# A change to a kernel

A Trainium2 kernel in raw Bass. Each change is traced through the code before it is run; then its result is given, and at the end why.

## The inputs

From the reference program:

~~~python
kernel_name = 'mk_flamingo_gated_d1_seqx_r4_4a5adc'
~~~

The reference program's inputs, by name, type and shape:

~~~text
x: float32 [32, 128, 1024]
ctx_4096: float32 [32, 128, 1024]
g_xattn: float32 [1]
g_ffn: float32 [1]
L0_xattn_Wq: float32 [1024, 1024]
L0_xattn_bq: float32 [1024]
L0_xattn_Wk: float32 [1024, 256]
L0_xattn_bk: float32 [256]
L0_xattn_Wv: float32 [1024, 256]
L0_xattn_bv: float32 [256]
L0_xattn_Wo: float32 [1024, 1024]
L0_xattn_bo: float32 [1024]
L0_ffn_weight: float32 [1024, 1024]
L0_ffn_bias: float32 [1024]
L0_ffn_lora_A: float32 [3, 16, 1024]
L0_ffn_lora_B: float32 [3, 1024, 16]
L0_ffn_lora_start_indices: int32 [4]
~~~

## The kernel

This version passes the check below. Parts that the changes do not touch are left out, as marked.

~~~python
from contextlib import ExitStack
import concourse.bass as bass
from concourse import mybir
F32 = mybir.dt.float32
F32R = mybir.dt.float32r
I32 = mybir.dt.int32
ALU = mybir.AluOpType
ACT = mybir.ActivationFunctionType
AX_X = mybir.AxisListType.X
P = 128
BATCHES = 32
PAIRS = BATCHES // 2
EMBED = 1024
KC = EMBED // P
NUM_KV = 8
GROUPS = 4
DH = 32
KVD = NUM_KV * DH
HALF = EMBED // 2
UNITS = 8
SCALE = float(DH) ** -0.5
EPS = 1e-5
ADAPTERS = 3
RANK = 16
LR = ADAPTERS * RANK
LO_ROW = 64
STACK = LO_ROW + LR
DMA = 16
HOMES = 200 * 1024
TERMS = 3
BLOCKS_FROM = 11
# ... lines 32 to 44 stand in the diff
S_ROWS = 3 * DH
class Step:
    def __init__(self, offset, loop=0, per=1):
        self.n = loop * per + offset
        self.offset, self.loop, self.per = offset, loop, per
    def __add__(self, k):
        return Step(self.offset + k, self.loop, self.per)
    def const(self):
        return isinstance(self.n, int)
    def within(self, count):
        return not self.const() or 0 <= self.n < count
    def at(self, n):
        return self.const() and self.n == n
    def slot(self, k):
        return self.n % k if self.const() else self.offset % k
    def uses(self, k):
        return self.n // k if self.const() else self.loop * (self.per // k) + self.offset // k
def need(engine, semaphore, count):
    if not isinstance(count, int) or count > 0:
        engine.wait_ge(semaphore, count)
def unit_of(a, s):
    return (a, s) if s >= 0 else (a + (-1), s + UNITS)
# ... lines 67 to 70 left out
class Memory:
    def __init__(self, nc, ctx):
        def sb(name, shape, dt=F32):
            return ctx.enter_context(nc.sbuf_tensor(name, shape, dt))
        def sem(name):
            return ctx.enter_context(nc.semaphore(name))
        def pair(name, shape, dt=F32):
            return [sb(f"{name}{i}", shape, dt) for i in range(2)]
        def hi_lo(name, shape):
            return [sb(f"{name}_{t}", shape, F32R) for t in ("hi", "lo")]
        self.sem = sem
        start, size = nc.bump_sbuf(HOMES)
        def home(name, shape, dt, offset):
            assert 0 <= offset < size - start
            return nc.alloc_sbuf_tensor_at(name, shape, dt, offset=start + offset)
        KB = 1024
        halves = [(60, 76), (92, 108)]
        self.wq = [[home(f"wq{h}_{t}", [P, KC, HALF], F32R, halves[h][i] * KB) for i, t in enumerate(("hi", "lo"))]
                   for h in range(2)]
        self.wkv = [home(f"wkv_{t}", [P, KC, 2 * KVD], F32R, (124 + 16 * i) * KB) for i, t in enumerate(("hi", "lo"))]
        self.wq_raw = [home(f"wq{h}_raw", [P, KC, HALF], F32, halves[h][1] * KB) for h in range(2)]
        self.wkv_raw = home("wkv_raw", [P, KC, 2 * KVD], F32, 140 * KB)
        self.wos = [[t[:, :, :] for t in self.wkv], [t[:, :, :] for t in self.wq[0]]]
# ... lines 94 to 107 stand in the diff
        self.cT_raw = home("cT_raw", [P, KC, 2, P], F32, 8 * KB)
        self.lb_raw = home("lb_raw", [P, EMBED], F32, 28 * KB)
        self.cT, self.xT = ([home(f"{n}_{t}", [P, KC, 2, P], F32R, (at + 8 * i) * KB) for i, t in enumerate(("hi", "lo"))]
                            for n, at in (("cT", 0), ("xT", 16)))
        self.probs = [home(f"probs{i}", [P, GROUPS, P], F32, 2 * i * KB) for i in range(4)]
        self.probsT = [home(f"probsT{i}", [P, GROUPS, P], F32, (8 + 2 * i) * KB) for i in range(4)]
        self.x1_out = [home(f"x1_out{i}", [P, EMBED], F32, (16 + 4 * i) * KB) for i in range(2)]
        self.x2_full = [home(f"x2_full{i}", [P, KC, P], F32, (8 + 4 * i) * KB) for i in range(2)]
        self.out_sb = self.x1_out
        self.lb_hi, self.lb_lo = (home(f"lb_{t}", [P, EMBED], F32R, (24 + 4 * i) * KB) for i, t in enumerate(("hi", "lo")))
        self.x_nat = [home(f"x_nat{i}", [P, EMBED], F32, (32 + 4 * i) * KB) for i in range(2)]
        self.atT = [home(f"atT_{t}", [P, KC, P], F32R, (32 + 4 * i) * KB) for i, t in enumerate(("hi", "lo"))]
        self.parts = [home(f"parts{i}", [P, HALF], F32, (32 + 2 * i) * KB) for i in range(4)]
        self.k_stack = [home(f"k_stack{i}", [P, 4, 2, P], F32R, (40 + 4 * i) * KB) for i in range(2)]
        self.k_out = [home(f"k_out_{t}", [P, 2, 2, P], F32R, (44 + 2 * i) * KB) for i, t in enumerate(("hi", "lo"))]
        self.ones = home("ones", [P, P], F32, 40 * KB)
        self.diagonals = [home(f"diagonals{i}", [P, 2, P], F32, (41 + i) * KB) for i in range(2)]
        self.raw_x = [home(f"raw_x{i}", [P, EMBED], F32, (48 + 4 * i) * KB) for i in range(2)]
        self.x1 = [home(f"x1_{i}", [P, EMBED], F32, (40 + 4 * i) * KB) for i in range(4)]
        self.bo_row = home("bo_row", [P, EMBED], F32, 56 * KB)
        self.x2_row = [home(f"x2_row{i}", [P, EMBED], F32, at * KB) for i, at in enumerate((56, 188))]
        self.q_ring = [[home(f"q_ring{i}_{t}", [P, 2, 2, P], F32R, (188 + 4 * i + 2 * j) * KB)
# ... lines 130 to 166 left out
class Signals:
    def __init__(self, sem):
# ... lines 169 to 193 left out
        self.x_biased, self.o_done, self.x1_ready = sem("x_biased"), sem("o_done"), sem("x1_ready")
# ... lines 195 to 200 left out
        self.lb_zeroed, self.lb_loaded, self.lb_hi, self.lb_lo = (
            sem(n) for n in ("lb_zeroed", "lb_loaded", "lb_hi_ready", "lb_lo_ready"))
# ... lines 203 to 206 left out
        self.x2_turned, self.x2_full, self.a_hi, self.a_lo, self.s_full, self.s_hi, self.s_lo = (
            sem(n) for n in ("x2_turned", "x2_full_ready", "a_hi", "a_lo", "s_full", "s_hi", "s_lo"))
        self.u_done, self.u_odd, self.u_sum, self.u_hi, self.u_lo = (
            sem(n) for n in ("u_done", "u_odd_ready", "u_sum_ready", "u_hi", "u_lo"))
        self.product, self.f_done = sem("product"), sem("f_done")
        self.copied, self.u2_ready, self.added = sem("part_copied"), sem("u2_ready"), sem("part_added")
# ... lines 213 to 231 left out
    with engine.Fori(0, 14) as loop:
        body(Step(2, loop, 2))
        body(Step(3, loop, 2))
    for n in range(30, BATCHES + 1):
        body(Step(n))
def feed_forward_loop(engine, body):
    body(Step(0))
    with engine.Fori(0, 7) as loop:
        body(Step(1, loop, 2))
        body(Step(2, loop, 2))
    body(Step(PAIRS - 1))
    body(Step(PAIRS))
LAST = Step(PAIRS - 1)
ALL_GROUPS = PAIRS * PAIR_GROUPS
KEYS_AND_VALUES_DONE = ALL_GROUPS - PAIR_GROUPS + FIRST_Q
def w_piece(m, w):
    k = 2 * (w % 4)
    if w < 8:
        return [t[:, k:k + 2, w // 4 * KVD:(w // 4 + 1) * KVD] for t in m.wkv + [m.wkv_raw]]
    h = w // 4 - 2
    return [t[:, k:k + 2, :] for t in m.wq[h] + [m.wq_raw[h]]]
# ... lines 253 to 259 stand in the diff
def wf_piece(m, o, h):
    return [t[:, 2 * h:2 * h + 2, :] for t in (*m.w_op[o], m.w_full[o])]
def wf_low(sems, o, h):
    n = WF_ORDER.index(o)
    return (sems[0], h + 1) if n == 0 else (sems[1], n) if h else (sems[0], n + 2)
BLOCK_LOADS = {(BLOCKS_FROM, 1): 0, (BLOCKS_FROM, 7): 1, (BLOCKS_FROM + 1, 1): 2, (BLOCKS_FROM + 1, 7): 3}
SUMS_MADE = {(BLOCKS_FROM + 1, 2): (S3, 0), (BLOCKS_FROM + 1, 3): (S3, 1), (BLOCKS_FROM + 1, 10): (S1, 0),
             (BLOCKS_FROM + 1, 11): (S1, 1), (BLOCKS_FROM + 2, 1): (S2, 0), (BLOCKS_FROM + 2, 2): (S2, 1),
             (BLOCKS_FROM + 2, 3): (A22, 0), (BLOCKS_FROM + 2, 10): (A22, 1)}
SUMS_STORED = {(BLOCKS_FROM + 2, 1): 0, (BLOCKS_FROM + 2, 7): 1, (BLOCKS_FROM + 3, 1): 2, (BLOCKS_FROM + 3, 7): 3}
def rows_of(t):
    return t.rearrange("p k t -> p (k t)")
def sync_program(nc, sp, m, g, args):
    wk_v, wv_v, wq_v, wo_v, wf_v = (args[n].rearrange("(k p) n -> p k n", p=P) for n in ("wk", "wv", "wq", "wo", "w_t"))
    def load_c(i, b):
        if not i.within(PAIRS):
            return
        src = args["ctx"][i.n * 2 + b]
        need(sp, g.projected, i.n * PAIR_GROUPS - PAIR_GROUPS + FIRST_Q)
        sp.dma_start(m.cT_raw[:, :, b, :], src.rearrange("p (k t) -> p k t", k=KC)).then_inc(g.c_loaded[b], DMA)
    def load_xt(i, b):
# ... lines 281 to 341 left out
    def load_wf(o):
        for h in range(2):
            if o in WF_SUMS:
                src = m.w_sums[o][:, 2 * h:2 * h + 2, :]
            else:
                k, n = WF_BLOCK[o][0] * KC // 2 + 2 * h, WF_BLOCK[o][1] * HALF
                src = wf_v[:, k:k + 2, n:n + HALF]
            sp.dma_start(wf_piece(m, o, h)[2], src).then_inc(g.wf_loaded[2 * o + h], DMA)
# ... lines 350 to 436 left out
    def attention(a):
# ... lines 438 to 450 left out
            store_q(LAST, 2)
            store_q(LAST, 3)
        else:
            store_x1(a + (-2))
            if not a.at(1):
                load_x_in(a)
        if not a.at(0):
            load_values(a + 1)
        if a.at(1):
            sp.dma_start(m.la[:, :, :], args["lora_a_t"].rearrange("(k p) r -> p k r", p=P)).then_inc(g.la_loaded, DMA)
        if a.at(BATCHES - 2):
            sp.wait_ge(g.lb_zeroed, 1)
            for rows, src in ((slice(0, LR), args["lora_b_t"]), (slice(LR, LR + 1), args["bias"].unsqueeze(0)),
                              (slice(LO_ROW, STACK), args["lora_b_t"])):
                sp.dma_start(m.lb_raw[rows, :], src).then_inc(g.lb_loaded, DMA)
            load_wf(A11)
        if a.at(BATCHES - 1):
            load_wf(A12)
            load_x1(Step(0), 0)
            load_wf(S1)
            load_x1(Step(0), 1)
# ... lines 472 to 479 stand in the diff
        load_q_stack(a + 2)
        if (a + 2).within(BATCHES):
            load_k_stack(a + 2)
    def store_out(i, k):
        if not i.within(PAIRS):
            return
        dst = args["out"][i.n * 2 + k]
        need(sp, g.out_ready, i.n * 4 + 2 + 2 * k)
        sp.dma_start(dst, m.out_sb[k][:, :]).then_inc(g.out_stored[k], DMA)
    def feed_forward(i):
        for k in range(2):
            store_out(i + (-1), k)
            load_x1(i + 1, k)
    load_c(Step(0), 0)
    load_w(0)
    load_c(Step(0), 1)
    for w in range(1, 4):
        load_w(w)
    for b in range(2):
        load_x_nat(Step(0), b)
    for w in range(4, 8):
# ... lines 501 to 527 left out
def tensor_program(nc, pe, m, g):
# ... lines 529 to 591 left out
    def out_projection(b, first, n):
        if not b.within(BATCHES):
            return
        for q in range(first, first + n):
# ... lines 596 to 600 left out
                if half == 0:
                    need(pe, g.x1_ready, b.n * 2 + h - 1)
            if b.at(0) and r % (2 * TERMS) == 0:
                pe.wait_ge(*by_turns(g.wo_lo, 4 * h + k // 2))
                if q == 0:
                    pe.wait_ge(g.drained, ALL_GROUPS)
            mm = nc.tensor.matmul(m.o_ps[h][:, :], m.atT[term // 2][:, k, :], m.wos[h][term % 2][:, k, :],
                                  start=(half == 0 and r == 0), stop=(half == 1 and r == GROUP_MM // 2 - 1))
            if half == 1 and r == GROUP_MM // 2 - 1:
                mm.then_inc(g.o_done, 1)
    def fill(a, s, part):
        if a.at(0):
            project(LAST, FIRST_Q + s, 12 * part, 12)
        else:
            out_projection(a + (-1), 6 * s + 3 * part, 3)
    def attention(a):
        for s in range(UNITS):
            scores(a, s)
            fill(a, s, 0)
            if s == 6:
                sum_values(a, 0)
# ... lines 622 to 629 stand in the diff
            return
        need(pe, g.x2_ready, i.n * 2 + b + 1)
        for f in range(2):
            if i.at(0) and b == 0:
                pe.wait_ge(g.probsT_ready[f], BATCHES * 4)
            need(pe, g.x2_full, i.n * 4 + 2 * b - 1 + f)
            need(pe, g.a_lo, i.n * 3 + (f - 1 if b == 0 else f + 1))
            for c in range(4):
                k = 4 * f + c
                mm = nc.tensor.transpose(m.turn_ps[f][:, c * P:(c + 1) * P], m.x2_row[b][:, k * P:(k + 1) * P], m.ident[:, :])
            mm.then_inc(g.x2_turned, 1)
    def lora_down(i, b):
        if not i.within(PAIRS):
            return
        if i.at(0) and b == 0:
            pe.wait_ge(g.la_loaded, DMA)
            pe.wait_ge(g.at_lo, 2 * BATCHES)
        need(pe, g.x2_full, i.n * 4 + 2 * b + 2)
        need(pe, g.u_lo, i.n * 2)
        for k in range(KC):
            row = LO_ROW * (k % 2)
# ... lines 651 to 653 left out
    def product(i, o):
        if not i.within(PAIRS):
            return
        ps = m.f_ps[PRODUCT_BANK[o]]
        if o in (A11, A12, A22):
            need(pe, g.a_lo, i.n * 3 + ON_TURN.index(o) + 1)
        else:
            need(pe, g.s_lo, i.n * 4 + SUMS.index(o) + 1)
        if o == A11:
            if i.at(0):
                pe.wait_ge(g.exp_done, BATCHES * UNITS)
            need(pe, g.out_ready, i.n * 4 - 3)
        if o == S1:
            need(pe, g.out_ready, i.n * 4 - 2)
        if o == S3:
            if i.at(0):
                pe.wait_ge(g.x1_ready, BATCHES * 2)
            need(pe, g.out_ready, i.n * 4 - 1)
        if o == S2:
            need(pe, g.u2_ready, i.n)
        if o in SECOND:
            need(pe, g.copied, i.n * 3 + SECOND.index(o) + 1)
        for r in range(PRODUCT_MM):
            k, term = divmod(r, TERMS)
            if i.at(0) and r % (2 * TERMS) == 0:
                pe.wait_ge(*wf_low(g.wf_lo, o, k // 2))
            mm = nc.tensor.matmul(ps[:, :], m.a_op[o][term // 2][:, k, :], m.w_op[o][term % 2][:, k, :],
                                  start=(r == 0), stop=(r == PRODUCT_MM - 1 and o not in SECOND))
        mm.then_inc(g.product, 1)
    def lora_up(i, q):
        if not i.within(PAIRS):
            return
        b, h = divmod(q, 2)
        ps = m.f_ps[BLOCK_BANK[q]]
        if i.at(0) and q == 0:
            pe.wait_ge(g.lb_lo, 1)
        need(pe, g.u_lo, i.n * 2 + b + 1)
        if q == 3:
            need(pe, g.out_ready, i.n * 4)
        cols = slice(h * HALF, (h + 1) * HALF)
        nc.tensor.matmul(ps[:, :], m.uT[b][:, :], m.lb_hi[:, cols], start=(q == 3), stop=False)
        nc.tensor.matmul(ps[:, :], m.uT[b][:, :], m.lb_lo[:, cols], start=False,
                         stop=True).then_inc(g.f_done, 1)
    def feed_forward(i):
        product(i, A11)
        lora_down(i, 0)
        lora_down(i, 1)
        product(i, S1)
        product(i, A12)
        lora_up(i, 0)
# ... lines 704 to 711 stand in the diff
        lora_up(i, 3)
    def spread_moments(b):
        if b == 0:
            pe.wait_ge(g.ones_ready, 1)
        pe.wait_ge(g.diagonals_ready, 2 * b + 2)
        nc.tensor.matmul(m.spread_ps[b][:, 0:2 * P], m.ones[:, :], m.diagonals[b][:, :, :].rearrange("p s t -> p (s t)"),
                         start=True, stop=True).then_inc(g.spread, 1)
    def projection(i, s):
        if i.at(0) and s in (2, 3):
            spread_moments(s - 2)
        project(i, s, 0, GROUP_MM)
    pe.wait_ge(g.ident_ready, 1)
    projection_loop(pe, projection)
    attention_loop(pe, attention)
    feed_forward_loop(pe, feed_forward)
def scalar_program(nc, act, m, g):
    def split_w(w):
        hi, _, raw = w_piece(m, w)
        act.wait_ge(g.w_loaded[w], DMA)
        nc.scalar.activation(hi, raw, ACT.Copy).then_inc(g.w_hi, 1)
    def split_wo(w):
        hi, _, raw = wo_piece(m, w)
        act.wait_ge(g.wo_loaded[w], DMA)
        nc.scalar.activation(hi, raw, ACT.Copy).then_inc(g.wo_hi, 1)
    def split_wf(o, h):
        hi, _, full = wf_piece(m, o, h)
        act.wait_ge(g.wf_loaded[2 * o + h], DMA)
        nc.scalar.activation(hi, full, ACT.Copy).then_inc(g.wf_hi, 1)
    def context_high(i, b):
# ... lines 741 to 744 left out
        nc.scalar.activation(m.cT[0][:, :, b, :], m.cT_raw[:, :, b, :], ACT.Copy).then_inc(g.c_hi, 1)
    def x_high(i, b):
        need(act, g.xn_ready, i.n * 2 + b + 1)
        need(act, g.projected, i.n * PAIR_GROUPS)
        nc.scalar.activation(m.xT[0][:, :, b, :], m.raw_x[b][:, :].rearrange("p (k t) -> p k t", k=KC),
                             ACT.Copy).then_inc(g.x_hi, 1)
# ... lines 751 to 792 left out
    def copy_probsT(b, s):
# ... lines 794 to 797 left out
        nc.scalar.activation(flat(m.probsT[s % 4][:, :, :]), m.turn_ps[s % 2][:, :], ACT.Copy).then_inc(g.probsT_ready[0], 1)
    def at_high(b, half):
        if not b.within(BATCHES):
            return
        need(act, g.values_summed, b.n * 2 + half + 1)
        need(act, g.o_done, b.n * 2 - 2 + half)
        nc.scalar.activation(flat(m.atT[0][:, 4 * half:4 * half + 4, :]), m.at_ps[:, :], ACT.Copy).then_inc(g.at_hi, 1)
    def attention(a):
        for s in range(UNITS):
            if a.at(0):
                drain_high(LAST, FIRST_Q + s - 1)
            if a.at(1) and s == 0:
                drain_high(LAST, PAIR_GROUPS - 1)
            exponentials(a, s)
            if s == 6:
                at_high(a, 0)
            if s == 2:
                at_high(a + (-1), 1)
            copy_probsT(*unit_of(a, s - 2))
            if a.at(0) and 2 <= s:
                split_wo(s - 2)
            if a.at(1) and s < 2:
                split_wo(6 + s)
# ... lines 821 to 831 stand in the diff
        need(act, g.u_done, i.n * 2 - 1 + b)
        need(act, g.s_full, i.n * 4)
        for f in range(2):
            need(act, g.x2_turned, i.n * 4 + 2 * b + f + 1)
            nc.scalar.activation(rows_of(m.x2_full[b][:, 4 * f:4 * f + 4, :]), m.turn_ps[f][:, :],
                                 ACT.Copy).then_inc(g.x2_full, 1)
            o = ((A11, A12), (None, A22))[b][f]
            if o is not None and o != A22:
                turned_high(i, o)
    def turned_high(i, o):
        if not i.within(PAIRS):
            return
        need(act, g.product, i.n * 7 - 7 + o + 1)
        nc.scalar.activation(rows_of(m.a_op[o][0][:, :, :]), m.turn_ps[int(o != A11)][:, :], ACT.Copy).then_inc(g.a_hi, 1)
    def sum_high(i, o):
        if not i.within(PAIRS):
            return
        need(act, g.s_full, i.n * 4 + SUMS.index(o) + 1)
        nc.scalar.activation(m.a_op[o][0][:, :, :], m.a_full[o][:, :, :], ACT.Copy).then_inc(g.s_hi, 1)
    def copy_part(i, o):
        if not i.within(PAIRS):
            return
        q = (A11, S1, S3).index(o)
        need(act, g.product, i.n * 7 + o + 1)
        if q == 0:
            if i.at(0):
                act.wait_ge(g.o_done, BATCHES * 2)
            need(act, g.u2_ready, i.n)
            need(act, g.added, i.n * 8 - 7)
        else:
            need(act, g.added, i.n * 8)
        nc.scalar.activation(m.parts[q][:, :], m.f_ps[PRODUCT_BANK[o]][:, :], ACT.Identity,
                             scale=m.tanhs[:, 1:2]).then_inc(g.copied, 1)
# ... lines 865 to 887 stand in the diff
            sum_high(i + 1, o)
    context_high(Step(0), 0)
    context_high(Step(0), 1)
    for w in range(8):
        split_w(w)
    drain_high(Step(0), 0)
    drain_high(Step(0), 1)
    split_w(8)
    x_high(Step(0), 0)
    split_w(9)
    x_high(Step(0), 1)
    for w in range(10, 16):
        split_w(w)
    projection_loop(act, projection)
    act.wait_ge(g.gates_loaded, 2 * DMA)
    nc.scalar.activation(m.tanhs[:, :], m.gates[:, :], ACT.Tanh).then_inc(g.gates_ready, 1)
    attention_loop(act, attention)
    feed_forward_loop(act, feed_forward)
def vector_program(nc, dve, m, g):
    def low_of(piece, sems, count):
        hi, lo, raw = piece
        nc.vector.tensor_tensor(lo, raw, hi, ALU.subtract).then_inc(sems[0], 1)
# ... lines 910 to 915 left out
    def wf_sum(o, h):
# ... lines 917 to 920 left out
        if o in (S2, A22):
            dve.wait_ge(g.wf_sum, 2 * (0 if o == S2 else 2) + h + 1)
        other = blocks[{S3: (0, 1), S1: (0, 0), S2: (1, 1), A22: (0, 0)}[o]]
        out = blocks[SUM_HOME[o]]
        nc.vector.tensor_tensor(out, out, other, ALU.add if o == S2 else ALU.subtract).then_inc(g.wf_sum, 1)
    def split_wf(o, h):
        hi, lo, full = wf_piece(m, o, h)
        dve.wait_ge(g.wf_hi, WF_ORDER.index(o) * 2 + h + 1)
        nc.vector.tensor_tensor(lo, full, hi, ALU.subtract).then_inc(g.wf_lo[0], 1)
    def x_low(i, b):
        need(dve, g.x_hi, i.n * 2 + b + 1)
        nc.vector.tensor_tensor(m.xT[1][:, :, b, :], m.raw_x[b][:, :].rearrange("p (k t) -> p k t", k=KC),
                                m.xT[0][:, :, b, :], ALU.subtract).then_inc(g.x_lo, 1)
    def drain_low(i, group):
# ... lines 935 to 954 left out
        nc.vector.scalar_tensor_tensor(out=lo, in0=ps, scalar=bias, in1=hi, op0=ALU.add,
                                       op1=ALU.subtract).then_inc(g.drained, 1)
# ... lines 957 to 972 left out
    def centre(i, b):
# ... lines 974 to 983 left out
        nc.vector.tensor_tensor(t, t, mean, ALU.subtract).then_inc(g.x_centred, 1)
# ... lines 985 to 1001 left out
        if i.at(0) and s in (3, 4):
# ... lines 1003 to 1068 left out
    def at_low(b, half):
# ... lines 1070 to 1073 left out
        nc.vector.tensor_tensor(lo, m.at_ps[:, :], hi, ALU.subtract).then_inc(g.at_lo, 1)
    def attended(b, h):
# ... lines 1076 to 1079 left out
        need(dve, g.o_done, b.n * 2 + h + 1)
# ... lines 1081 to 1084 left out
    def attention(a):
        for s in range(UNITS):
            maxima(a, s)
            inverse_sums(*unit_of(a, s - 1))
            if s == 0:
                attended(a + (-2), 1)
            if s == 6:
                attended(a + (-1), 0)
                at_low(a, 0)
            if s == 2:
                at_low(a + (-1), 1)
            copy_probsT(*unit_of(a, s - 2))
            if a.at(0):
                drain_low(LAST, FIRST_Q + s - 1)
                if s in (3, 5, 7):
                    split_wo(s - 3)
                if s == 1:
                    dve.wait_ge(g.gates_ready, 1)
                    dve.wait_ge(g.bo_loaded, DMA)
                    nc.vector.tensor_scalar(m.bo_row[:, :], m.bo_row[:, :], m.tanhs[:, 0:1], None,
                                            ALU.mult).then_inc(g.bo_scaled, 1)
            if a.at(1):
                if s == 0:
                    drain_low(LAST, PAIR_GROUPS - 1)
# ... lines 1109 to 1127 stand in the diff
            return
        if i.at(0) and b == 0:
            dve.wait_ge(g.x_biased, BATCHES)
        tile = 2 * i.slot(2) + b
        need(dve, g.x1_loaded[tile], i.uses(2) * DMA + DMA)
        for h in range(2):
            nc.vector.bn_stats(m.stats[b][:, h, :], m.x1[tile][:, h * HALF:(h + 1) * HALF]).then_inc(g.stats2, 1)
    def before_norm(i, b):
        if i.within(PAIRS):
            need(dve, g.stats2, i.n * 4 + 2 * b + 2)
    def norm(i, b):
        if not i.within(PAIRS):
            return
        x1 = m.x1[2 * i.slot(2) + b][:, :]
        nc.vector.bn_aggr(m.mean_var[b][:, :], flat(m.stats[b][:, :, :])).then_inc(g.mean2, 1)
        need(dve, g.mean2, i.n * 2 + b + 1)
        nc.vector.tensor_scalar(m.var_eps[b][:, :], m.mean_var[b][:, 1:2], EPS, None, ALU.add).then_inc(g.var2, 1)
        need(dve, g.rstd2, i.n * 2 + b + 1)
        need(dve, g.x2_turned, i.n * 4 - 2 + 2 * b)
        nc.vector.tensor_scalar(m.x2_row[b][:, :], x1, m.mean_var[b][:, 0:1], m.rstd[b][:, 0:1],
                                ALU.subtract, ALU.mult).then_inc(g.x2_ready, 1)
    def a_low(i, o):
        if not i.within(PAIRS):
            return
        need(dve, g.a_hi, i.n * 3 + ON_TURN.index(o) + 1)
        hi, lo = (rows_of(t[:, :, :]) for t in m.a_op[o])
        nc.vector.tensor_tensor(lo, m.turn_ps[int(o != A11)][:, :], hi, ALU.subtract).then_inc(g.a_lo, 1)
    def sum_low(i, o):
        if not i.within(PAIRS):
            return
        n = SUMS.index(o)
        need(dve, g.s_hi, i.n * 4 + n + 1)
        if o in (S1, S2):
            need(dve, g.s_full, i.n * 4 + SUMS.index(S2 if o == S1 else S4) + 1)
        nc.vector.tensor_tensor(m.a_op[o][1][:, :, :], m.a_full[o][:, :, :], m.a_op[o][0][:, :, :],
                                ALU.subtract).then_inc(g.s_lo, 1)
    def second_sum(i):
        if not i.within(PAIRS):
            return
        need(dve, g.product, i.n * 7 + S2 + 1)
        need(dve, g.copied, i.n * 3 + 1)
        need(dve, g.added, i.n * 8)
        nc.vector.scalar_tensor_tensor(out=m.parts[3][:, :], in0=m.f_ps[PRODUCT_BANK[S2]][:, :], scalar=m.tanhs[:, 1:2],
                                       in1=m.parts[0][:, :], op0=ALU.mult, op1=ALU.add).then_inc(g.u2_ready, 1)
    def outputs(i, q):
        if not i.within(PAIRS):
            return
# ... lines 1175 to 1181 stand in the diff
        nc.vector.scalar_tensor_tensor(out=m.out_sb[b][:, cols], in0=m.f_ps[BLOCK_BANK[q]][:, :], scalar=m.tanhs[:, 1:2],
                                       in1=m.x1[2 * i.slot(2) + b][:, cols], op0=ALU.mult,
                                       op1=ALU.add).then_inc(g.out_ready, 1)
    def split_u(i, b):
        if not i.within(PAIRS):
            return
        n = i.n * 2 + b
        cols = slice(b * P, (b + 1) * P)
        u_sum = m.u_ps[0:LR, (2 + b) * P:(3 + b) * P]
        need(dve, g.u_done, i.n * 2 + 2)
        nc.vector.tensor_scalar(m.u_odd[:, :], m.u_ps[LO_ROW:STACK, cols], m.mask[LO_ROW:STACK, bass.ds(n, 1)], None,
                                ALU.mult).then_inc(g.u_odd, 1)
        need(dve, g.u_odd, n + 1)
        nc.vector.scalar_tensor_tensor(out=u_sum, in0=m.u_ps[0:LR, cols], scalar=m.mask[0:LR, bass.ds(n, 1)],
                                       in1=m.u_odd[:, :], op0=ALU.mult, op1=ALU.add).then_inc(g.u_sum, 1)
        need(dve, g.u_sum, n + 1)
        need(dve, g.f_done, i.n * 4 - 2 + 2 * b)
        nc.vector.tensor_copy(m.uT[b][0:LR, :], u_sum).then_inc(g.u_hi, 1)
        need(dve, g.u_hi, n + 1)
        nc.vector.tensor_tensor(m.uT[b][LO_ROW:STACK, :], u_sum, m.uT[b][0:LR, :], ALU.subtract).then_inc(g.u_lo, 1)
# ... lines 1202 to 1237 stand in the diff
    for w in (0, 2):
        split_w(w)
    row_stats(Step(0), 0)
    row_stats(Step(0), 1)
    for b in range(2):
        before_variance(Step(0), b)
        variance(Step(0), b)
    dve.wait_ge(g.ident_ready, 1)
    for b in range(2):
        dve.wait_ge(g.rstd_ready, b + 1)
        for k in range(2):
            nc.vector.tensor_scalar(m.diagonals[b][:, k, :], m.ident[:, :], m.mean_var[b][:, k:k + 1], None,
                                    ALU.mult).then_inc(g.diagonals_ready, 1)
    for w in (4, 6):
        split_w(w)
    for b in range(2):
        centre(Step(0), b)
        scale(Step(0), b)
        if b == 0:
            split_w(8)
    x_low(Step(0), 0)
# ... lines 1259 to 1270 left out
def gpsimd_program(nc, pool, m, g):
    def low_of(piece, sems):
        hi, lo, raw = piece
        nc.gpsimd.tensor_tensor(lo, raw, hi, ALU.subtract).then_inc(sems[1], 1)
# ... lines 1275 to 1280 left out
    def split_wf(o):
        hi, lo, full = wf_piece(m, o, 1)
        pool.wait_ge(g.wf_hi, WF_ORDER.index(o) * 2 + 2)
        nc.gpsimd.tensor_tensor(lo, full, hi, ALU.subtract).then_inc(g.wf_lo[1], 1)
    def context_low(i, b):
# ... lines 1286 to 1288 left out
        nc.gpsimd.tensor_tensor(m.cT[1][:, :, b, :], m.cT_raw[:, :, b, :], m.cT[0][:, :, b, :], ALU.subtract).then_inc(g.c_lo, 1)
# ... lines 1290 to 1307 left out
        nc.gpsimd.tensor_tensor(m.probs[s % 4][:, :, :], m.probs[s % 4][:, :, :],
                                m.inv_sum[:, s, :].unsqueeze(2).broadcast_to([P, GROUPS, P]),
                                ALU.mult).then_inc(g.probs_ready, 1)
    def bias_x(b):
        if not b.within(BATCHES):
            return
        if b.at(0):
            pool.wait_ge(g.bo_scaled, 1)
        need(pool, g.x_in_loaded[b.slot(2)], b.uses(2) * DMA + DMA)
        t = m.raw_x[b.slot(2)][:, :]
        nc.gpsimd.tensor_tensor(t, t, m.bo_row[:, :], ALU.add).then_inc(g.x_biased, 1)
    def attention(a):
        for s in range(UNITS):
            divide(*unit_of(a, s - 1))
            if s == 4:
                bias_x(a)
            if a.at(0) and s in (4, 6):
                split_wo(s - 3)
            if a.at(1) and s in (0, 2):
                split_wo(5 + s)
            if a.at(BATCHES - 2) and s == 1:
# ... lines 1329 to 1338 stand in the diff
        if not i.within(PAIRS):
            return
        need(pool, g.var2, i.n * 2 + b + 1)
        need(pool, g.x2_ready, i.n * 2 + b - 1)
        nc.gpsimd.tensor_tensor(m.rstd[b][:, :], m.var_eps[b][:, :], m.minus_half[:, :], ALU.pow).then_inc(g.rstd2, 1)
    def operand_sum(i, o):
        if not i.within(PAIRS):
            return
        n = SUMS.index(o)
        a11, a12, a21, a22 = (m.x2_full[b][:, 4 * h:4 * h + 4, :] for b in range(2) for h in range(2))
        s1, s2 = m.a_full[S1][:, :, :], m.a_full[S2][:, :, :]
# ... lines 1350 to 1355 stand in the diff
    def add_part(i, n):
        if not i.within(PAIRS):
            return
        q, part, behind = ADDITIONS[n]
        b, h = divmod(q, 2)
        x = m.x1[2 * i.slot(2) + b][:, h * HALF:(h + 1) * HALF]
        if part == 3:
            need(pool, g.u2_ready, i.n + 1)
        else:
            need(pool, g.copied, i.n * 3 + part + 1)
        if behind is not None:
            need(pool, g.added, i.n * 8 + behind + 1)
        nc.gpsimd.tensor_tensor(x, x, m.parts[part][:, :], ALU.add).then_inc(g.added, 1)
    def feed_forward(i):
# ... lines 1370 to 1393 stand in the diff
    nc.gpsimd.memset(m.ident[:, :], 0.0).then_inc(g.ident_zeroed, 1)
    nc.gpsimd.memset(m.minus_half[:, :], -0.5).then_inc(g.ident_zeroed, 1)
    nc.gpsimd.memset(m.ones[:, :], 1.0).then_inc(g.ones_ready, 1)
    pool.wait_ge(g.ident_zeroed, 2)
    nc.gpsimd.affine_select(out=m.ident[:, :], in_=m.ident[:, :], compare_op=ALU.not_equal, fill=1.0,
                            base=0, pattern=[[-1, P]], channel_multiplier=1).then_inc(g.ident_ready, 1)
    context_low(Step(0), 1)
    for w in (1, 3):
        split_w(w)
    for b in range(2):
        inverse_std(Step(0), b)
    for w in (5, 7, 9, 11):
        split_w(w)
    for b in range(2):
        inverse_std(Step(1), b)
    projection_loop(pool, projection)
    attention_loop(pool, attention)
    feed_forward_loop(pool, feed_forward)
def build_program(nc, x, x_t, ctx_in, g_xattn, g_ffn, wq, bq, wk, bk, wv, bv, wo, bo, w_t, bias, lora_a_t, lora_b_t,
                  starts, out):
    args = dict(x=x, x_t=x_t, ctx=ctx_in, g_xattn=g_xattn, g_ffn=g_ffn, wq=wq, bq=bq, wk=wk, bk=bk, wv=wv, bv=bv, wo=wo,
# ... lines 1415 to 1463 left out
~~~

## The check

Each version is built for the chip and then run in the instruction-level simulator with its race detector on. The run must end, and the outputs must be finite and agree with the reference within bounds. A version can fail by a data race, a semaphore race, a deadlock, NaN or inf, wrong values, a read of memory that it has not written, or a refusal by the build. The simulator fills memory that was never written with NaN and refuses most reads of bytes that still belong to an earlier tile.

## Change 1, to the kernel above

~~~diff
--- before.py
+++ after.py
@@ -32,13 +32,13 @@
 GROUP_MM = KC * TERMS
 PAIR_GROUPS = 12
 FIRST_Q = 4
-A11, S1, A12, S4, S3, S2, A22 = PRODUCTS = range(7)
-PRODUCT_BANK = (0, 1, 0, 1, 2, 3, 2)
+A11, S1, A12, S4, S2, S3, A22 = PRODUCTS = range(7)
+PRODUCT_BANK = (0, 1, 0, 1, 3, 2, 2)
 SECOND = (A12, S4, A22)
 BLOCK_BANK = (0, 1, 2, 4)
 SUMS = (S1, S2, S4, S3)
 ON_TURN = (A11, A12, A22)
-ADDITIONS = ((0, 0, None), (1, 1, None), (3, 1, None), (2, 2, None), (3, 2, 2), (1, 3, 1), (2, 3, 3), (3, 3, 4))
+ADDITIONS = ((0, 0, None), (1, 1, None), (3, 1, None), (1, 3, 1), (2, 3, None), (3, 3, 2), (2, 2, 4), (3, 2, 5))
 PRODUCT_MM = KC // 2 * TERMS
 Q_STACK_TERMS = (0, 0, 1)
 K_STACK_TERMS = (0, 1, 0)
@@ -94,14 +94,14 @@
         self.wo_raw = [self.wkv_raw[:, :, :], self.wq_raw[0][:, :, :]]
         self.q_stack = [home(f"q_stack{i}", [P, 4, KC, P], F32R, (156 + 16 * i) * KB) for i in range(2)]
         self.w_op, self.w_full = [], []
-        for o, at in zip(PRODUCTS, (92, 156, 108, 172, 124, 140, 60)):
+        for o, at in zip(PRODUCTS, (92, 156, 108, 172, 140, 124, 60)):
             self.w_op.append([home(f"w_op{o}_{t}", [P, KC // 2, HALF], F32R, (at + 8 * i) * KB)
                               for i, t in enumerate(("hi", "lo"))])
             self.w_full.append(home(f"w_full{o}", [P, KC // 2, HALF], F32, (at + 8) * KB))
         self.w_block = {block: home(f"w_block{block[0]}{block[1]}", [P, KC // 2, HALF], F32, at * KB)
                         for block, at in (((0, 1), 156), ((0, 0), 164), ((1, 1), 172), ((1, 0), 180))}
         self.a_op, self.a_full = [], []
-        for o, at in zip(PRODUCTS, (0, 76, 4, 84, 196, 80, 192)):
+        for o, at in zip(PRODUCTS, (0, 196, 4, 84, 80, 76, 192)):
             self.a_op.append([home(f"a_op{o}_{t}", [P, KC // 2, P], F32R, (at + 2 * i) * KB)
                               for i, t in enumerate(("hi", "lo"))])
             self.a_full.append(home(f"a_full{o}", [P, KC // 2, P], F32, (at + 2) * KB))
@@ -253,7 +253,7 @@
 def wo_piece(m, w):
     k = 2 * (w % 4)
     return [t[:, k:k + 2, :] for t in m.wos[w // 4] + [m.wo_raw[w // 4]]]
-WF_ORDER = (A11, S1, A12, S4, S3, S2, A22)
+WF_ORDER = tuple(PRODUCTS)
 WF_SUMS = (S3, S1, S2, A22)
 WF_BLOCK = {A11: (0, 0), A12: (1, 0), S4: (1, 1)}
 SUM_HOME = {S3: (1, 1), S1: (0, 1), S2: (0, 0), A22: (1, 0)}
@@ -472,8 +472,8 @@
             load_wf(S4)
         if a.at(BATCHES):
             sp.wait_ge(g.o_done, BATCHES * 2 - 1)
+            load_wf(S2)
             load_wf(S3)
-            load_wf(S2)
             sp.wait_ge(g.o_done, BATCHES * 2)
             load_wf(A22)
             store_x1(a + (-1))
@@ -622,8 +622,8 @@
             if s == 2:
                 sum_values(a + (-1), 1)
             turn_probs(*unit_of(a, s - 2))
-            if a.at(BATCHES) and s in (5, 7):
-                turn_x2(Step(0), (s - 5) // 2)
+            if a.at(BATCHES) and s in (5, 6):
+                turn_x2(Step(0), s - 5)
             fill(a, s, 1)
     def turn_x2(i, b):
         if not i.within(PAIRS):
@@ -704,8 +704,8 @@
         product(i, S4)
         lora_up(i, 1)
         turn_x2(i + 1, 0)
+        product(i, S2)
         product(i, S3)
-        product(i, S2)
         turn_x2(i + 1, 1)
         product(i, A22)
         lora_up(i, 2)
@@ -821,11 +821,14 @@
             if a.at(BATCHES):
                 if s in (1, 2):
                     split_wf(A11, s - 1)
-                if s in (3, 4, 5):
+                if s in (3, 4, 7):
                     for h in range(2):
-                        split_wf((S1, A12, S4)[s - 3], h)
-                if s >= 6:
-                    turned_x2(Step(0), s - 6)
+                        split_wf({3: S1, 4: A12, 7: S4}[s], h)
+                if s in (5, 6):
+                    turned_x2(Step(0), s - 5)
+                if s == 6:
+                    act.wait_ge(g.lb_loaded, 3 * DMA)
+                    nc.scalar.activation(m.lb_hi[:, :], m.lb_raw[:, :], ACT.Copy).then_inc(g.lb_hi, 1)
     def turned_x2(i, b):
         if not i.within(PAIRS):
             return
@@ -865,23 +868,19 @@
     def feed_forward(i):
         if i.at(0):
             turned_high(i, A22)
-            act.wait_ge(g.lb_loaded, 3 * DMA)
-            nc.scalar.activation(m.lb_hi[:, :], m.lb_raw[:, :], ACT.Copy).then_inc(g.lb_hi, 1)
             for o in SUMS:
                 sum_high(i, o)
         copy_part(i, A11)
         if i.at(0):
             for h in range(2):
-                split_wf(S3, h)
+                split_wf(S2, h)
         copy_part(i, S1)
         if i.at(0):
-            for h in range(2):
-                split_wf(S2, h)
+            for o in (S3, A22):
+                for h in range(2):
+                    split_wf(o, h)
         turned_x2(i + 1, 0)
         copy_part(i, S3)
-        if i.at(0):
-            for h in range(2):
-                split_wf(A22, h)
         turned_x2(i + 1, 1)
         turned_high(i + 1, A22)
         for o in SUMS:
@@ -1109,19 +1108,21 @@
                 if s == 1:
                     split_wo(6)
             if a.at(BATCHES):
-                if s in (1, 4):
-                    row_stats2(Step(0), s // 4)
-                    before_norm(Step(0), s // 4)
-                    norm(Step(0), s // 4)
-                if s in (2, 3):
-                    split_wf(A11, s - 2)
-                if s == 4:
+                if s in (1, 2):
+                    row_stats2(Step(0), s - 1)
+                    before_norm(Step(0), s - 1)
+                    norm(Step(0), s - 1)
+                if s in (3, 4):
+                    split_wf(A11, s - 3)
+                if s == 5:
+                    a_low(Step(0), A11)
+                    a_low(Step(0), A12)
+                if s == 6:
                     split_wf(S1, 0)
-                if s == 5:
                     split_wf(A12, 0)
                 if s == 7:
-                    a_low(Step(0), A11)
-                    a_low(Step(0), A12)
+                    dve.wait_ge(g.lb_hi, 1)
+                    nc.vector.tensor_tensor(m.lb_lo[:, :], m.lb_raw[:, :], m.lb_hi[:, :], ALU.subtract).then_inc(g.lb_lo, 1)
                     attended(Step(BATCHES - 1), 1)
     def row_stats2(i, b):
         if not i.within(PAIRS):
@@ -1175,7 +1176,7 @@
         b, h = divmod(q, 2)
         cols = slice(h * HALF, (h + 1) * HALF)
         need(dve, g.f_done, i.n * 4 + q + 1)
-        need(dve, g.added, i.n * 8 + (q + 5 if q else 1))
+        need(dve, g.added, i.n * 8 + (1, 4, 7, 8)[q])
         if i.at(0) and h == 0:
             dve.wait_ge(g.x1_stored[b], BATCHES // 2 * DMA)
         need(dve, g.out_stored[b], i.n * DMA)
@@ -1202,36 +1203,36 @@
     def feed_forward(i):
         if i.at(0):
             a_low(i, A22)
-            for o in (S1, S2, S4):
-                sum_low(i, o)
+            sum_low(i, S1)
             split_wf(S4, 0)
-            dve.wait_ge(g.lb_hi, 1)
-            nc.vector.tensor_tensor(m.lb_lo[:, :], m.lb_raw[:, :], m.lb_hi[:, :], ALU.subtract).then_inc(g.lb_lo, 1)
-        sum_low(i, S3)
+            sum_low(i, S2)
+            sum_low(i, S4)
         row_stats2(i + 1, 0)
         before_norm(i + 1, 0)
         split_u(i, 0)
         split_u(i, 1)
+        if i.at(0):
+            split_wf(S2, 0)
+        sum_low(i, S3)
         norm(i + 1, 0)
         if i.at(0):
             split_wf(S3, 0)
-            split_wf(S2, 0)
         row_stats2(i + 1, 1)
         before_norm(i + 1, 1)
         outputs(i, 0)
         norm(i + 1, 1)
+        if i.at(0):
+            split_wf(A22, 0)
         a_low(i + 1, A11)
         a_low(i + 1, A12)
-        if i.at(0):
-            split_wf(A22, 0)
         second_sum(i)
         outputs(i, 1)
         a_low(i + 1, A22)
         sum_low(i + 1, S1)
+        sum_low(i + 1, S2)
+        sum_low(i + 1, S4)
         outputs(i, 2)
         outputs(i, 3)
-        sum_low(i + 1, S2)
-        sum_low(i + 1, S4)
     need(dve, g.c_hi, 1)
     nc.vector.tensor_tensor(m.cT[1][:, :, 0, :], m.cT_raw[:, :, 0, :], m.cT[0][:, :, 0, :],
                             ALU.subtract).then_inc(g.c_lo, 1)
@@ -1329,10 +1330,10 @@
                 pool.wait_ge(g.projected, ALL_GROUPS)
                 nc.gpsimd.memset(m.lb_raw[:, :], 0.0).then_inc(g.lb_zeroed, 1)
             if a.at(BATCHES):
-                if s in (3, 5):
-                    split_wf((S1, A12)[s // 2 - 1])
-                if s in (1, 4):
-                    inverse_std2(Step(0), s // 4)
+                if s in (3, 4):
+                    split_wf((S1, A12)[s - 3])
+                if s in (1, 2):
+                    inverse_std2(Step(0), s - 1)
                 if s == 6:
                     split_wf(S4)
     def inverse_std2(i, b):
@@ -1350,6 +1351,8 @@
         in0, in1 = {S1: (a21, a22), S3: (a11, a21), S2: (s1, a11), S4: (a12, s2)}[o]
         need(pool, g.x2_full, i.n * 4 + 4)
         need(pool, g.product, i.n * 7 - 7 + o + 1)
+        if i.at(0) and o == S2:
+            pool.wait_ge(g.o_done, BATCHES * 2)
         if o in (S2, S4):
             need(pool, g.s_full, i.n * 4 + SUMS.index(S1 if o == S2 else S2) + 1)
         nc.gpsimd.tensor_tensor(m.a_full[o][:, :, :], in0, in1, ALU.add if o == S1 else ALU.subtract).then_inc(g.s_full, 1)
@@ -1370,24 +1373,24 @@
         if i.at(0):
             for o in SUMS:
                 operand_sum(i, o)
-        for n in range(3):
-            add_part(i, n)
+        add_part(i, 0)
+        if i.at(0):
+            split_wf(S2)
+        add_part(i, 1)
         inverse_std2(i + 1, 0)
+        add_part(i, 2)
         if i.at(0):
             split_wf(S3)
         inverse_std2(i + 1, 1)
         if i.at(0):
-            split_wf(S2)
-        add_part(i, 3)
-        add_part(i, 4)
-        if i.at(0):
             split_wf(A22)
-        add_part(i, 5)
+        for n in range(3, 6):
+            add_part(i, n)
         operand_sum(i + 1, S1)
         operand_sum(i + 1, S2)
+        operand_sum(i + 1, S4)
         add_part(i, 6)
         add_part(i, 7)
-        operand_sum(i + 1, S4)
         operand_sum(i + 1, S3)
     nc.gpsimd.iota(m.batch_i[:, :], pattern=[[1, BATCHES]], base=0, channel_multiplier=0).then_inc(g.batch_ready, 1)
     nc.gpsimd.iota(m.row_i[:, :], pattern=[[0, 1]], base=0, channel_multiplier=1).then_inc(g.batch_ready, 1)
~~~

### Trace

1. Hunks in order.
 - Numbering: S2 becomes 4 and S3 becomes 5; `PRODUCT_BANK` permuted; `ADDITIONS` reordered.
 - Homes: `w_op` list permuted; `a_op` list gives S1 196 and S3 76.
 - `WF_ORDER` is now the product order.
 - Sync: S2 loads before S3 at a=32.
 - PE: second `turn_x2` moves from s=7 to s=6; S2 multiplies before S3.
 - ACT: `turned_x2` at s=5,6, `lb_hi` at s=6, S4 split at s=7; feed-forward splits reordered.
 - DVE: both norms at s=1,2; splits, `a_low`, `lb_lo` and `sum_low` moved; `outputs` waits on `(1, 4, 7, 8)[q]`.
 - Pool: splits and `inverse_std2` moved; new `o_done` wait for S2; additions and operand sums reordered.

2. Numbering. PE issues A11, S1, A12, S4, S2, S3, A22, so `i.n * 7 + o + 1` counts correctly. Banks by name are unchanged: S2 in 3, S3 and A22 in 2. `w_op` by name is also unchanged: S2 at 140, S3 at 124. The `SECOND` wait for A22 is `copied` 3, and `copy_part` still runs A11, S1, S3.

3. Additions. The old and new sets of (quarter, part) are the same eight pairs. For `behind`: n=3 (1,3) follows n=1; n=5 (3,3) follows n=2; n=6 (2,2) follows n=4; n=7 (3,2) follows n=5. Each names the previous write of the same x1 quarter. The last additions per quarter are n=0, 3, 6, 7, giving counts 1, 4, 7, 8, as the tuple has. Reuse of `parts` waits on `added` i*8-7 or i*8 and on `u2_ready`; the last reader of parts[0] in the previous trip is still n=0, plus `second_sum`.

4. Weight split counts. ACT order is A11, S1, A12, S4, S2, S3, A22, which matches `WF_ORDER`. DVE increments `wf_lo[0]`: A11 1,2; S1 3; A12 4; S4 5; S2 6; S3 7; A22 8, equal to n+2. Pool increments `wf_lo[1]`: S1 1 through A22 6, equal to n.

5. Does the earlier second turn let operands overwrite live output weights? `wos[1]` is `wq[0]`: hi 60–76, lo 76–92, 2 KiB per k. The q decoding is in left-out lines, but after `fill(a, 6, 0)` nine matmuls, q=39..47, remain. If they are k=5..7 of h=1, lo k=5 is at 86–88, exactly `a_full[S4]` (84+2). Once x2_full is 4, Pool could write there early. The order is S1, S2, S4, S3. S1 now lies at 196–200, outside 60–92. Before S2 stands `pool.wait_ge(g.o_done, BATCHES * 2)`, and S4 (84) and S3 (76) follow it on Pool, whose wait blocks its later issue. ACT `sum_high` of S2, S4, S3 waits on `s_full` 2 and up, after that wait. Closed whichever way q decodes.

6. Region 196–200 for S1. The printed q ring, at 188–196, ends just below; its stores of LAST are at the start of attention. Other homes in left-out lines cannot be seen. Formerly S3 went there with the same waits, `x2_full` 4 and `product`. The x2_full count now comes one unit earlier, still after every score and transposition of batch 31.

7. S2 now runs before S3, yet only S3 has `pe.wait_ge(g.x1_ready, BATCHES * 2)`. Can S2 start bank 3 while `attended(31, 1)` reads an aliasing bank? The bank aliasing is left out. S2 at i=0 waits on `s_lo` 2 and, at r=0, on `wf_lo[0]` 6. Both are DVE increments issued after `attended` at s=7, on the queue the Trainium skill's TensorE page calls strict FIFO. There is a second chain: DVE's `split_wf(S2, 0)` comes after `row_stats2(1, 0)`, which waits on `x1_loaded[2]`. Sync issues that load in its feed-forward, after `store_x1` of batch 31, whose body is left out but must wait for the batch's x1. Bank 3 is thus ordered behind the read.

8. Attention tail, a=32, for a cycle.
 - DVE s=1,2: norms need `rstd2` from Pool s=1,2, which need `var2` from inside `norm`. x1_loaded[1] comes from sync at a=31; that load's waits are left out, but nothing of a=32 past s=2 is apparent.
 - PE s=5 needs x2_ready 1, probsT_ready 128 (ACT at s=0, DVE at s=1).
 - ACT s=5 takes x2_turned 1,2 and raises a_hi 1,2; DVE s=5 raises a_lo 1,2.
 - PE s=6, b=1: x2_ready 2, x2_full 1,2, a_lo 1,2. All earlier. ACT s=6 takes x2_turned 3,4 and then `lb_hi`.
 - DVE s=6: `attended(31, 0)` needs o_done 63, from PE s=5 or 7 depending on unseen decoding; PE by then waits on nothing DVE does later. Then S1 and A12 splits need wf_hi 3 and 5, ACT s=3,4.
 - DVE s=7: lb_hi, from ACT s=6; o_done 64, from PE s=7. Pool s=6 S4 needs wf_hi 8, ACT s=7. No cycle.

9. Memory of the early work. `x2_row[0]` at 56 lies over `bo_row`; `row_stats2` waits `x_biased` 32 first. A11 and A12 operands at 0–8 lie over `probs`, last transposed by PE at s=1, before x2_turned. x2_full at 8–16 lies over `probsT`, read by `sum_values` at s=2, earlier on PE. `lb_hi` at 24 lies over xT, finished before the `projected` wait that guarded `lb_zeroed`. `lb_lo` shares 28–32 with `lb_raw` in place, after `lb_hi`.

10. Turn banks. PE rewrites turn_ps[0] for b=1 after x2_full 1 and a_lo 1, turn_ps[1] after 2 and 2; DVE `a_low` waits a_hi, so ACT and DVE do not share a bank at that moment.

11. Feed-forward at i=0. DVE: A22 low needs a_hi 3 (ACT's first act); sum_low S1 needs s_full 2, S2 needs 3, S4 needs s_hi 3; s_lo order S1, S2, S4, S3 equals `SUMS`. Pool add1 needs copied 2, PE S1 needs s_lo 1: available. norm(1,0) needs rstd2 3, Pool after add1. norm(1,1) follows outputs(0,0), which needs added 1 and f_done 1. PE turn(1,1) needs a_lo 4,5, issued by DVE before `second_sum`. add3 needs u2_ready 1, from DVE's `second_sum`, which needs PE S2, before turn(1,1). operand_sum(1, S1..S4) needs x2_full 8 and products 2, 5, 4: all ahead. sum_low(1, S4) needs s_full 7, raised before add6; outputs(0,2) needs added 7, raised after, by Pool alone. No cycle.

12. Middle and last. At i=1: copy S1 needs added 8, PE A11 needs out_ready 1, S1 2, S3 3, turned_x2(2,0) s_full 8, which operand S3 supplies after add7. For i+1=16, `within` drops the extra work on every engine alike. In-place a_full/lo for S1 and S2 still waits on the dependent sum.

13. Weighing. No fault is found. The riskiest new access is Pool writing `a_full[S4]` and its neighbours over output weights still being multiplied, closed by `pool.wait_ge(g.o_done, BATCHES * 2)`. Residual doubt lies in left-out homes near 196 and in `load_x1`. The forecast is a pass.

Verdict before the run: it passes the check (chance of passing: 84 in 100).

### Result

The version passed the check. It also gave the right result on a Trainium2 chip.

## Why change 1 passed

A near version failed with a data race:

~~~text
RaceCondition: Single-core race (core 0)
WRITE(a_full3_96) without proper synchronization with prior op READ(wq0_lo_50) which is PE instruction #8459, but this WRITE is only synchronized with PE instructions through #8457.
Prior Instruction I-4261 :  PE Matmult out=[dt.float32@bank6_set:[[512, 128], [1, 512]]] in=[dt.float32r@wq0_lo_50_set+2560:[[4096, 128], [1, 512]], dt.float32r@atT_hi_128_set+640:[[1024, 128], [1, 128]]] start_tensor_calc=False stop_tensor_calc=False tile_size=(128, 128) tile_position=(0, 0) 
[cut]
~~~

From that version to this one:

~~~diff
--- before.py
+++ after.py
@@ -102,5 +102,5 @@
                         for block, at in (((0, 1), 156), ((0, 0), 164), ((1, 1), 172), ((1, 0), 180))}
         self.a_op, self.a_full = [], []
-        for o, at in zip(PRODUCTS, (0, 76, 4, 84, 80, 196, 192)):
+        for o, at in zip(PRODUCTS, (0, 196, 4, 84, 80, 76, 192)):
             self.a_op.append([home(f"a_op{o}_{t}", [P, KC // 2, P], F32R, (at + 2 * i) * KB)
                               for i, t in enumerate(("hi", "lo"))])
@@ -1352,4 +1352,6 @@
         need(pool, g.x2_full, i.n * 4 + 4)
         need(pool, g.product, i.n * 7 - 7 + o + 1)
+        if i.at(0) and o == S2:
+            pool.wait_ge(g.o_done, BATCHES * 2)
         if o in (S2, S4):
             need(pool, g.s_full, i.n * 4 + SUMS.index(S1 if o == S2 else S2) + 1)
~~~

The easiest place to break is the second `turn_x2` moved from s=7 to s=6. Pool's operand sums wait on `x2_full` 4, and ACT now raises it after a transposition with output matmuls q=39..47 of batch 31 still behind it on PE. `a_full[S4]` lies at 84+2 = 86 KiB; `wos[1]`'s lo tensor is `wq0_lo` at 76, 2 KiB per k, so k=5 is 86–88.

The near run names this pair: WRITE `a_full3` (index 3 is S4) against a matmul reading `wq0_lo_50_set+2560`, and 2560/512 = 5. PE sync reached #8457, the read is #8459.

The differing lines are the S1/S3 home swap and `pool.wait_ge(g.o_done, BATCHES * 2)` before S2. The wait covers S4, which follows S2 on Pool: 64 is raised by batch 31's last output matmul, and matmuls complete in program order (Trainium skill, TensorE page). S1 issues ahead of the wait, at 196; the swap without the wait is not run.

Before the change, s=7 protected S4: only q=45..47 (k=7, hi at 74–76 and lo at 90–92) remained, and no operand sum lies there. The rule, from the message and code: a write needs a semaphore path from every earlier read of those bytes by another engine.

The trace in hindsight. Step 5 decided it: it named `a_full[S4]` over lo k=5 at 86–88, nine matmuls left, and the closing wait. Its reading of q was conditional; the message confirms k=5. Recounted and holding: `wf_lo[0]` 1..8, `wf_lo[1]` 1..6, `added` 1, 4, 7, 8, products 2, 5, 4, `a_lo` 4 and 5. Steps resting on left-out lines: 6 (tenants of 196–200), 7 (that `store_x1` "must wait for the batch's x1" is a guess), and 8 (q decoding for `o_done` 63, and the waits in `load_x1`). The simulator pass settles those doubts for its race detector; for the chip there is one right result.

To carry over. When a step that raises a semaphore moves earlier among matmuls, list the matmuls now behind it and check every write that semaphore releases against the bytes they still read.
